# A change to a kernel

A Trainium2 kernel in raw Bass. Each change is traced through the code before it is run; then its result is given, and at the end why.

## The inputs

From the reference program:

~~~python
kernel_name = 'mk_flamingo_gated_d4_seqx_r8_b9ae39'
~~~

The reference program's inputs, by name, type and shape:

~~~text
x: float32 [8, 56, 128]
ctx_1024: float32 [8, 1500, 128]
mask_BxS2_ff1: float32 [8, 1500]
mask_BxS2_bk0: bool [8, 1500]
g_xattn: float32 [4]
g_ffn: float32 [4]
L0_xattn_wq: float32 [128, 128]
L0_xattn_wk: float32 [128, 128]
L0_xattn_wv: float32 [128, 128]
L0_xattn_ln_gamma: float32 [128]
L0_xattn_ln_beta: float32 [128]
L0_xattn_dense_w: float32 [128, 128]
L0_xattn_dense_b: float32 [128]
L0_ffn_w_gate: float32 [512, 128]
L0_ffn_w_up: float32 [512, 128]
L0_ffn_w_down: float32 [128, 512]
L1_xattn_q_w: float32 [128, 128]
L1_xattn_q_b: float32 [128]
L1_xattn_k_w: float32 [128, 128]
L1_xattn_k_b: float32 [128]
L1_xattn_v_w: float32 [128, 128]
L1_xattn_v_b: float32 [128]
L1_xattn_o_w: float32 [128, 128]
L1_xattn_o_b: float32 [128]
L1_ffn_router_w: float32 [16, 128]
L1_ffn_gate_up_w: float32 [16, 128, 256]
L1_ffn_down_w: float32 [16, 128, 128]
L1_ffn_shared_gate_w: float32 [256, 128]
L1_ffn_shared_up_w: float32 [256, 128]
L1_ffn_shared_down_w: float32 [128, 256]
L2_xattn_ln_x_w: float32 [128]
L2_xattn_ln_x_b: float32 [128]
L2_xattn_ln_l_w: float32 [128]
L2_xattn_ln_l_b: float32 [128]
L2_xattn_Wq: float32 [128, 512]
L2_xattn_Wkv: float32 [128, 1024]
L2_xattn_q_scale: float32 [64]
L2_xattn_k_scale: float32 [64]
L2_xattn_Wo: float32 [512, 128]
L2_xattn_ln_o_w: float32 [128]
L2_xattn_ln_o_b: float32 [128]
L2_ffn_w1: float32 [512, 128]
L2_ffn_b1: float32 [512]
L2_ffn_w2: float32 [128, 512]
L2_ffn_b2: float32 [128]
L2_ffn_gamma: float32 [128]
L2_ffn_beta: float32 [128]
L3_xattn_Wv: float32 [128, 128]
L3_xattn_Wk: float32 [128, 128]
L3_xattn_Wq: float32 [128, 128]
L3_xattn_Wo: float32 [128, 128]
L3_xattn_bo: float32 [128]
L3_ffn_gate_w: float32 [8, 128]
L3_ffn_gate_up_w: float32 [8, 1024, 128]
L3_ffn_down_w: float32 [8, 128, 512]
~~~

## The kernel

This version passes the check below. Parts that the changes do not touch are left out, as marked.

~~~python
from contextlib import ExitStack, contextmanager
import numpy as np
import concourse.bass as bass
from concourse import mybir
F32 = mybir.dt.float32
F16 = mybir.dt.float16
BF16 = mybir.dt.bfloat16
U8 = mybir.dt.uint8
ALU = mybir.AluOpType
ACT = mybir.ActivationFunctionType
AX = mybir.AxisListType
D = 128
B = 8
S = 56
N = B * S
NT = 4
TT = N // NT
# ... lines 18 to 21 left out
H16, HD16 = 16, 8
# ... lines 23 to 31 left out
for _name, _n in (("ident", D), ("blk", D), ("causal", S), ("cosq", N), ("sinq", N), ("cosk", N), ("sink", N),
                  ("rot", D), ("mean", D), ("hmask", 16), ("numA", 3 * D), ("denA", 3 * D),
# ... lines 34 to 37 left out
def constants():
# ... lines 39 to 43 left out
    put("ident", np.eye(D))
    put("blk", f[:, None] // HD16 == f[None, :] // HD16)
    causal = np.where(np.arange(S)[None, :] > np.arange(64)[:, None], NEG, 0.0)
    put("causal", np.concatenate([causal, causal]))
    half = HD16 // 2
# ... lines 49 to 52 left out
    put("sink", sin)
    put("cosq", cos * np.float32(HD16 ** -0.5))
    put("sinq", sin * np.float32(HD16 ** -0.5))
    rot = np.zeros((D, D))
    for i in f:
        if i % HD16 < half:
            rot[i + half, i] = -1.0
        else:
            rot[i - half, i] = 1.0
    put("rot", rot)
    put("mean", np.ones((D, D)))
    put("hmask", f[:, None] // HD16 == np.arange(16)[None, :])
    num_a, den_a = np.zeros((D, 3, D)), np.zeros((D, 3, D))
    num_b, den_b = np.zeros((D, 2, D)), np.zeros((D, 2, D))
    for g in range(4):
        for h in range(3):
            for d in range(HD16):
                num_a[32 * g + 8 * h + d, h, (3 * g + h) * 8 + d] = 1.0
                den_a[32 * g + 24, h, (3 * g + h) * 8 + d] = 1.0
    for g in range(2):
        for h in range(2):
            for d in range(HD16):
                num_b[32 * g + 8 * h + d, h, (12 + 2 * g + h) * 8 + d] = 1.0
                den_b[32 * g + 16, h, (12 + 2 * g + h) * 8 + d] = 1.0
    put("numA", num_a)
    put("denA", den_a)
    put("numB", num_b)
    put("denB", den_b)
    put("rank", np.tile(16.0 - np.arange(16), (D, 1)))
    put("gmask", f[:, None] // 32 == np.arange(4)[None, :])
    sel = np.zeros((D, 2, 4, D), np.float16)
    for g in range(4):
        for hh in range(4):
            for d in range(HD16):
                src = (4 * g + hh) * 8 + d
                sel[src, 0, g, 32 * hh + 8 + d] = 1.0
                sel[src, 0, g, 32 * hh + 16 + d] = 1.0
                sel[src, 1, g, 32 * hh + 24 + d] = 1.0
    pad = np.zeros((2, 8, C), np.float16)
    pad[0] = 1.0
    return c, sel, pad
A_LOADS = 8
N_LOADS = 14
# ... lines 96 to 105 stand in the diff
class Chain:
    def __init__(self, eng, sem):
        self.eng, self.sem, self.n, self.turns = eng, sem, 0, None
    def step(self, ins):
        ins.then_inc(self.sem, 1)
        self.n += 1
    def sync(self):
        self.eng.wait_ge(self.sem, self.n if self.turns is None else self.turns + self.n)
    def link(self, ins):
        self.step(ins)
        self.sync()
    @contextmanager
    def loop(self, i, per_turn, turns):
        before = self.n
        self.turns = i * per_turn
        yield
        assert self.n - before == per_turn, self.n - before
        self.turns = None
        self.n = before + per_turn * turns
class Count:
    def __init__(self, eng, sem):
        self.eng, self.sem, self.n = eng, sem, 0
    def next(self, k=1):
        self.n += k
        self.eng.wait_ge(self.sem, self.n)
def a_uses(b):
    return 0 if isinstance(b, int) and b == 0 else 21 * b - 12
def build(nc, io, out):
    ctx = ExitStack()
    with ctx:
        def sb(name, shape, dt=F32):
            return ctx.enter_context(nc.sbuf_tensor(name, shape, dt))[tuple(slice(0, n) for n in shape)]
        def sem(name):
            return ctx.enter_context(nc.semaphore(name))
# ... lines 140 to 143 left out
        d_att = nc.dram_tensor("d_att", (B, H16, S, HD16), F32).ap()
# ... lines 145 to 147 left out
        ps = ctx.enter_context(nc.psum_tensor("ps", [128, 8, 512], F32))
        cst = sb("cst", [D, CST_N])
        sel = sb("sel", [D, 2, 4, D], F16)
        vec = sb("vec", [D, len(V128), D])
# ... lines 152 to 180 left out
        def cs(name, rows=D):
            a, b = CST[name]
            return cst[0:rows, a:b]
        ident = cs("ident")
        def spread(name, rows=TT, n=NT):
            return vec[0:rows, V128.index(name), :].unsqueeze(1).broadcast_to([rows, n, D])
# ... lines 187 to 224 left out
        xT3 = carve([D, N])
# ... lines 226 to 242 left out
        kvt = carve([D, B, D])
# ... lines 244 to 246 left out
        c56 = carve([TT, NT, D])
        c56T = carve([D, N])
        k1T = carve([D, N])
        q1T = carve([D, N + 8])
        v1 = carve([S, B, H16, HD16 + 1])
        w_l1 = carve([D, 4, D])
        w_col1 = carve([D, 2])
# ... lines 254 to 296 left out
        at[0] = core_end
        h3 = [carve([D, 4, N]) for _ in range(2)]
        ld_c = [sem(f"context_loaded{i}") for i in range(2)]
        ld_a, ld_w = sem("first_weights_loaded"), sem("weights_loaded")
        a_ready, v3_ones = sem("first_weights_ready"), sem("l3_value_blocks_set")
        ld_x = sem("x_loaded")
        st = [sem(f"context_results_stored{i}") for i in range(2)]
        a_full, a_free = sem("act_banks_full"), sem("act_banks_free")
        d_full, d_free = sem("dve_banks_full"), sem("dve_banks_free")
        v3_free = sem("value_banks_free")
        wsum_in, wsum = sem("weight_sums_ready"), sem("weight_sums_summed")
        w_ready = sem("weights_ready")
        c_var, c_sd = sem("context_variance"), sem("context_deviation")
        c_hat, c_lned = sem("context_normalised"), sem("context_affine")
        l0_var, l0_sd = sem("l0_variance"), sem("l0_deviation")
        l0_kn, l0_kaff = sem("l0_keys_normalised"), sem("l0_keys_affine")
        l0_w, l0_rhs = sem("l0_value_weights"), sem("l0_rhs_ready")
        l0_kp = sem("l0_kprime_ready")
        k_hi_ready, cln_hi = sem("l3_k_hi_ready"), sem("context_hi_ready")
        qt_hi = sem("l2_queries_hi_ready")
        sq_used = sem("l2_squares_used")
        acc_full, acc_used = sem("kv_sums_full"), sem("kv_sums_used")
        rn_sq, rn_sd = sem("l2_key_squares"), sem("l2_key_norms")
        dve_s, pool_s, act_s = sem("dve_steps"), sem("pool_steps"), sem("act_steps")
        pe_passed = sem("tensor_waits_passed")
        operand, product = sem("operand_ready"), sem("product_ready")
        to_act, from_act = sem("act_input_ready"), sem("act_output_ready")
        ln_var, ln_rstd = sem("variance_ready"), sem("rstd_ready")
        ctx_done = sem("context_pass_done")
# ... lines 326 to 331 stand in the diff
        l1_o, l1_on, l1_ot = sem("l1_out"), sem("l1_out_normalised"), sem("l1_out_transposed")
        l1_done = sem("l1_pair_done")
        ex_ld = [sem(f"expert_loaded{i}") for i in range(2)]
        ex_gu, ex_act, ex_h = sem("expert_gate_up"), sem("expert_activated"), sem("expert_hidden")
        ex_dn, ex_w, ex_acc = sem("expert_down"), sem("expert_weighted"), sem("expert_added")
        ld_m = sem("layer_weights_loaded")
        st_m = sem("latents_stored")
        l2_ld = [sem(f"l2_loaded{i}") for i in range(2)]
        l2_s, l2_sc, l2_p, l2_pv = sem("l2_sim"), sem("l2_scaled"), sem("l2_probs"), sem("l2_pv_tile")
        l2_m = sem("l2_joined_matrices")
        ld_rn = sem("latent_key_norms_loaded")
        l2_zero = sem("l2_queries_zeroed")
        l2_on, l2_t, l2_done = sem("l2_out_normalised"), sem("l2_out_transposed"), sem("l2_batch_done")
        l3_ld = [[sem(f"l3_keys_loaded{i}_{u}") for u in range(3)] for i in range(2)]
        l3_ldv = [sem(f"l3_values_loaded{i}") for i in range(2)]
        l3_pad = sem("l3_pad_loaded")
        l3_q, l3_mx, l3_mxd = sem("l3_queries_ready"), sem("l3_max_sim"), sem("l3_max_done")
        l3_dg, l3_sh, l3_row = sem("l3_maxima_ready"), sem("l3_maxima_turned"), sem("l3_shift_rows_ready")
        l3_s, l3_p, l3_pv, l3_o = sem("l3_sim"), sem("l3_probs"), sem("l3_pv_tile"), sem("l3_out_copied")
        st_out = sem("out_stored")
        lat_ready, l3_free, out_ready = sem("latents_ready"), sem("l2_memory_free"), sem("out_ready")
        block = ctx.enter_context(nc.Block())
        def batch(t, b):
            names = "abcd"[:len(t.shape) - 2]
            return t[bass.ds(b, 1)].rearrange("o p " + " ".join(names) + " -> (o p) " + " ".join(names))
        k3_in = d_k3.rearrange("n g e (s d) c -> n s (g e) d c", s=3)
        @block.sync
        def _(sp):
            def load_context(b, p):
# ... lines 361 to 365 left out
            first = [(ident, io["cst"][:, 0:D]), (w_l0[:, 0, :], io["L0_wk"]), (w_l0[:, 1, :], io["L0_wv"]),
                     (w_k3, io["L3_wkT"]), (w_v3, io["L3_wvT"]),
                     (em, io["mask"].rearrange("b (p j) -> p b j", j=KT)), (w_k2, io["L2_wk"]),
                     (vec[:, 0:n_first, :], io["vec"][0:n_first].unsqueeze(0).broadcast_to([D, n_first, D]))]
            for dst, src in first:
                sp.dma_start(dst, src).then_inc(ld_a, 16)
            load_context(1, 1)
            rest = [(wraw, io["wquant"]), (cst[:, D:CST_N], io["cst"][:, D:CST_N]),
                    (vec[:, n_first:, :], io["vec"][n_first:].unsqueeze(0)
                     .broadcast_to([D, len(V128) - n_first, D])),
                    (sel, io["sel"]), (kmask, io["kmask"].rearrange("b (p j) -> p b j", j=KT)),
                    (w_q0, io["L0_wq"]), (w_d0, io["L0_wd"]), (w_r3, io["L3_router"]), (w_q3, io["L3_wqT"]),
                    (w_o3, io["L3_woT"]), (qks, io["qks"].unsqueeze(0).broadcast_to([D, 2, HD8])),
                    (b1v, io["b1"].unsqueeze(0).broadcast_to([D, FF])),
                    (gates, io["gates"].unsqueeze(0).broadcast_to([D, 8])),
                    (x, io["x"].rearrange("(t p) d -> p t d", p=TT))]
            for dst, src in rest:
                sp.dma_start(dst, src).then_inc(ld_w, 16)
# ... lines 384 to 404 left out
            for e in range(2):
                sp.dma_start(c56[S * e:S * e + S], io["ctx"].rearrange("(t e) s d -> e s t d", e=2)[e, 0:S])\
                    .then_inc(l1_ld, 16)
            sp.dma_start(w_l1, io["L1_w"]).then_inc(l1_ld, 16)
            sp.dma_start(w_col1, io["L1_cols"]).then_inc(l1_ld, 16)
            sp.dma_start(w_r1, io["L1_router"]).then_inc(l1_ld, 16)
            for dst, name in ((w_kT2, "L2_wkT"), (w_vT2, "L2_wvT"), (w_o2, "L2_wo"), (w_q2, "L2_wq"),
                              (qk_col, "qk_cols")):
                sp.dma_start(dst, io[name]).then_inc(ld_m, 16)
# ... lines 414 to 417 left out
            sp.wait_ge(l0_att, 1)
            sp.dma_start(d_att.rearrange("b h n e -> n (b h) e"), at0.rearrange("n b (h e) -> n (b h) e", h=H16))\
# ... lines 420 to 442 left out
            sp.wait_ge(ln_rstd, RSTD["latent_k"])
# ... lines 444 to 463 left out
            for p in range(2):
                for hh in range(4):
                    sp.dma_start(kst[p][32 * hh:32 * hh + 8],
                                 io["pad"][min(hh, 1)].unsqueeze(1).broadcast_to([8, 4, C])).then_inc(l3_pad, 16)
# ... lines 468 to 492 left out
        def _(pe):
            op = Count(pe, operand)
            def transposes(src, k):
                for t in range(NT):
                    last = pe.transpose(ps[0:D, k, TT * t:TT * t + TT], src[:, t, :], ident[0:TT, 0:TT])
                last.then_inc(product, 1)
            def by_tokens(srcT, w, k, cols=D):
# ... lines 500 to 502 left out
                mm.then_inc(product, 1)
# ... lines 504 to 523 left out
            def context(b, p, loads, first=False):
# ... lines 525 to 533 left out
                for u in range(3):
                    k = bank_a(b, u)
                    for j in range(4):
                        mm = pe.transpose(ps[0:D, k, KP * j:KP * j + KP], c_in[p][:, 4 * u + j, :],
                                          ident[0:KP, 0:KP])
# ... lines 539 to 559 left out
                                       start=True, stop=True)
                    mm.then_inc(d_full, 1)
                if first:
                    pe.wait_ge(wsum_in, 1)
                    pe.matmul(ps[0:D, 7, 0:5], cs("mean"), mw, start=True, stop=True).then_inc(wsum, 1)
                else:
                    l2_keys(b, 1 - p, 9)
                pe.wait_ge(c_lned, b + 1)
                for u in range(3):
                    k = bank_d(6 + u)
                    for j in range(4):
                        mm = pe.transpose(ps[0:D, k, KP * j:KP * j + KP], cln[p][:, 4 * u + j, :],
                                          ident[0:KP, 0:KP])
                    mm.then_inc(d_full, 1)
            context(0, 0, 1, first=True)
            with pe.Fori(0, B // 2 - 1) as i:
                context(2 * i + 1, 1, i + 1)
                context(2 * i + 2, 0, i + 2)
            context(B - 1, 1, B // 2)
            l0_sums(B - 1, 1)
            l2_keys(B, 1, 0)
            op.next()
            for b in range(B):
                mm = pe.transpose(ps[0:D, b // 4, D * (b % 4):D * (b % 4) + D], kv_all[:, b, 0:D], ident)
            mm.then_inc(product, 1)
            op.next()
            for b in range(B):
                mm = pe.matmul(ps[0:D, 2 + b // 4, D * (b % 4):D * (b % 4) + D], kvt[:, b, :], w_l0[:, 1, :],
                               start=True, stop=True)
# ... lines 589 to 596 stand in the diff
            for b in range(B):
                pe.matmul(ps[0:S, 6 + b // 4, D * (b % 4):D * (b % 4) + D], xT[:, S * b:S * b + S], kvm[:, b, :],
                          start=True, stop=True)
# ... lines 600 to 616 stand in the diff
            by_tokens(xT2, w_d0[:, :], 0)
            def quantised_ffn(first, n_first, second):
                op.next()
                zps = ps[0:D, 0, 0:256].bitcast(BF16)
                for t in range(NT):
                    mm = pe.transpose(zps[:, TT * t:TT * t + TT], zq[:, t, :], ident_h[0:TT, 0:TT])
                mm.then_inc(product, 1)
                op.next()
                for t in range(NT):
                    for m in range(n_first):
                        mm = pe.matmul(ps[0:TT, t + 4 * m, :], zqT[:, TT * t:TT * t + TT], wquant[:, first + m, :],
                                       start=True, stop=True)
                mm.then_inc(product, 1)
                op.next()
                for c in range(4):
                    hps = ps[0:D, c // 2, 256 * (c % 2):256 * (c % 2) + 256].bitcast(BF16)
                    for t in range(NT):
                        mm = pe.transpose(hps[:, TT * t:TT * t + TT], hq[:, t, D * c:D * c + D],
                                          ident_h[0:TT, 0:TT])
                mm.then_inc(product, 1)
                op.next()
                for t in range(NT):
                    for c in range(4):
                        mm = pe.matmul(ps[0:TT, 2, D * t:D * t + D], hqT[:, c, TT * t:TT * t + TT],
# ... lines 641 to 646 stand in the diff
            op.next()
            pe.matmul(ps[0:D, 1, 0:N], w_l1[:, 0, :], xT, start=True, stop=True).then_inc(product, 1)
            op.next()
            pe.matmul(ps[0:D, 2, 0:N], cs("rot"), q1T[:, 0:N], start=True, stop=True).then_inc(product, 1)
            op.next()
            def scores1(i):
                pe.wait_ge(l1_kq, i + 1)
                if i:
                    pe.wait_ge(l1_sr, i)
                for e in range(2):
                    at = (2 * i + e) * S
                    for half in range(2):
                        mm = pe.matmul(ps[64 * e:64 * e + 64, half, 0:8 * S], q1T[:, at:at + 64],
                                       kblk[i % 2][:, e, 8 * half:8 * half + 8, :].rearrange("p h s -> p (h s)"),
                                       start=True, stop=True)
                mm.then_inc(l1_s, 1)
            def turn_probs1(i):
                pe.wait_ge(l1_p, i + 1)
                for h in range(16):
                    mm = pe.transpose(ps[0:S, 2 + h // 4, D * (h % 4):D * (h % 4) + D], pr1[i % 2][:, h, :], ident)
                mm.then_inc(l1_t, 1)
            def out1(i):
                pe.wait_ge(l1_pt, i + 1)
                if i:
                    pe.wait_ge(l1_on, i)
                for e in range(2):
                    for h in range(16):
                        mm = pe.matmul(ps[64 * e:64 * e + 64, 6, 9 * h:9 * h + 9], pT1[:, h, 64 * e:64 * e + 64],
                                       v1[:, 2 * i + e, h, :], start=True, stop=True)
                mm.then_inc(l1_o, 1)
            def turn_out1(i):
                pe.wait_ge(l1_on, i + 1)
                if i:
                    pe.wait_ge(l1_done, i)
                pe.transpose(ps[0:D, 7, 0:D], o1, ident).then_inc(l1_ot, 1)
            scores1(0)
            for i in range(1, NT + 1):
                if i < NT:
                    scores1(i)
                if i > 1:
                    turn_out1(i - 2)
                turn_probs1(i - 1)
                out1(i - 1)
            turn_out1(NT - 1)
            pe.wait_ge(l1_done, NT)
            by_tokens(xT2, w_l1[:, 3, :], 0)
            pe.wait_ge(ld_m, 5 * 16)
            for h in range(H8):
                r, c = 64 * (h % 2), h // 2
                mm = pe.matmul(ps[0:D, 6 + h % 2, D * c:D * c + D], w_vT2[r:r + 64, c, :], w_o2[r:r + 64, c, :],
                               start=True, stop=True)
            mm.then_inc(l2_m, 1)
            op.next()
            transposes(z, 0)
            op.next()
# ... lines 702 to 711 left out
            def expert1(turn, s, more=True):
# ... lines 713 to 718 left out
                for t in range(NT):
                    mm = pe.matmul(ps[0:TT, 6 + s % 2, D * t:D * t + D],
                                   (xT2, xT3)[s % 2][:, TT * t:TT * t + TT], w1(s % G1, s // G1 % 2, 2),
# ... lines 722 to 733 left out
            for w in (w_q2, w_k2):
                for t in range(NT):
                    mm = pe.matmul(ps[0:TT, t if w is w_q2 else 4 + t, :], xT[:, TT * t:TT * t + TT], w,
                                   start=True, stop=True)
                    if w is w_q2 or t == NT - 1:
                        mm.then_inc(product, 1)
            op.next()
            for c in range(4):
                for t in range(NT):
                    mm = pe.transpose(ps[0:D, c, TT * t:TT * t + TT], big[:, t, D * c:D * c + D],
                                      ident[0:TT, 0:TT])
            mm.then_inc(product, 1)
            op.next()
            for h in range(H8):
                mm = pe.matmul(ps[0:D, (4 + h) % 8, 0:N], w_kT2[:, h // 2, :], qT2[:, h, :], start=True, stop=True)
                if h % 4 == 3:
                    mm.then_inc(product, 1)
# ... lines 751 to 761 left out
            def pv2(b, p, t):
                rows = KP if t < KT else S
                pe.wait_ge(l2_p, (KT + 1) * b + t + 3)
                for c in range(4):
                    dst = ps[0:TT, 4 + 2 * p, 129 * c:129 * c + 129] if c < 3 else ps[0:TT, 5 + 2 * p, 0:129]
                    mm = pe.matmul(dst, pexp[(t + p) % 2][0:rows, TT * c:TT * c + TT], cln_s[p][0:rows, t, :],
                                   start=(t == 0 and c in (0, 3)), stop=(t == KT), skip_group_check=True)
                mm.then_inc(l2_pv, 1)
            def turn2(b):
                pe.wait_ge(l2_on, b)
                pe.wait_ge(l2_done, b)
                for c in range(4):
                    mm = pe.transpose(ps[0:D, 2, TT * c:TT * c + TT], onrm[:, c, :], ident[0:TT, 0:TT])
# ... lines 775 to 796 left out
            mm.then_inc(product, 1)
# ... lines 798 to 801 left out
            pe.matmul(ps[0:D, 1, 0:N], w_q3[:, :], xT, start=True, stop=True).then_inc(product, 1)
# ... lines 803 to 806 left out
            mm.then_inc(product, 1)
# ... lines 808 to 816 left out
            def turn_maxima(bn):
                pe.wait_ge(l3_dg, bn + 1)
                pe.transpose(ps[0:8, MAX_BANKS[0], 0:TT], m3, ident[0:TT, 0:TT]).then_inc(l3_sh, 1)
# ... lines 820 to 868 left out
            for k, names in enumerate((("numA", "numB"), ("denA", "denB"))):
                parts = [(cs(names[0])[:, D * h:D * h + D], oA[:, :, h, :]) for h in range(3)]
                parts += [(cs(names[1], 64)[:, D * h:D * h + D], oB[:, :, h, :]) for h in range(2)]
# ... lines 872 to 874 left out
            mm.then_inc(product, 1)
# ... lines 876 to 908 left out
        def _(act):
# ... lines 910 to 925 left out
            def context(b, p, loads, first=False, more=True):
                for u in range(3):
                    k = bank_a(b, u)
                    act.copy(cT[p][:, 4 * u:4 * u + 4, :].rearrange("p j n -> p (j n)"), ps[0:D, k, 0:4 * KP])\
# ... lines 930 to 933 left out
                for u in range(3):
                    act.wait_ge(d_full, 9 * b + u + 1)
                    act.copy(k_hi[p][:, 500 * u:500 * u + 500], ps[0:D, 3 + u, 0:500]).then_inc(k_hi_ready, 1)
                act.wait_ge(l0_kn, b + 1)
                for u in range(6):
# ... lines 939 to 942 left out
                    act.copy(kraw[:, 2 * u:2 * u + 2, :], src[:, :, 0, :]).then_inc(a_free, 1)
                if first:
                    act.wait_ge(v3_ones, 4)
                for u in range(3):
                    act.wait_ge(d_full, 9 * b + 3 + u + 1)
                    src = ps[0:KP, 3 + u, :].rearrange("p (j n) -> p j n", j=4)
                    dst = v3[p][:, 4 * u:4 * u + 4, :]
                    act.copy(dst[:, :, 0:128].rearrange("p j (g c) -> p j g c", c=32)[:, :, :, 0:24],
                             src[:, :, 0:96].rearrange("p j (g c) -> p j g c", c=24))
                    act.copy(dst[:, :, 128:192].rearrange("p j (g c) -> p j g c", c=32)[:, :, :, 0:16],
                             src[:, :, 96:128].rearrange("p j (g c) -> p j g c", c=16))\
                        .then_inc(v3_free, 1)
                def deviations():
                    if more:
                        deviation(b + 1)
                    act.wait_ge(l0_var, b + 1)
                    act.activation(sm[:, 8, :], sm[:, 7, :], ACT.Sqrt).then_inc(l0_sd, 1)
                if first:
                    deviations()
                else:
                    l2_squares(b, 9, deviations)
                for u in range(3):
                    act.wait_ge(d_full, 9 * b + 6 + u + 1)
                    act.copy(clnT[p][:, 0, 500 * u:500 * u + 500], ps[0:D, 3 + u, 0:500]).then_inc(cln_hi, 1)
            context(0, 0, 1, first=True)
            with act.Fori(0, B // 2 - 1) as i:
                context(2 * i + 1, 1, i + 1)
                context(2 * i + 2, 0, i + 2)
            context(B - 1, 1, B // 2, more=False)
            l2_squares(B, 0)
            act.wait_ge(rn_sq, 1)
            rn_flat = rn[:, :, :, :].rearrange("p b t h -> p (b t h)")
# ... lines 975 to 980 stand in the diff
            def heads_joined1(i):
                act.wait_ge(l1_ot, i + 1)
                act.copy(xT2[:, 2 * i * S:2 * (i + 1) * S].rearrange("p (e s) -> p e s", e=2),
                         ps[0:D, 7, 0:D].rearrange("p (e s) -> p e s", e=2)[:, :, 0:S]).then_inc(l1_done, 1)
            for i in range(NT):
                act.wait_ge(l1_m, i + 1)
                if i > 1:
                    act.wait_ge(l1_t, i - 1)
                act.activation(pr1[i % 2], sc1[i % 2], ACT.Exp).then_inc(l1_p, 1)
                if i > 1:
                    heads_joined1(i - 2)
                act.wait_ge(l1_t, i + 1)
                if i:
                    act.wait_ge(l1_o, i)
                act.copy(pT1.rearrange("p (k h) n -> p k (h n)", k=4), ps[0:S, 2:6, :]).then_inc(l1_pt, 1)
            heads_joined1(NT - 2)
            heads_joined1(NT - 1)
            act.wait_ge(l2_m, 1)
            act.copy(m2.rearrange("p (c r) n -> p r c n", r=2),
                     ps[0:D, 6:8, :].rearrange("p r (c n) -> p r c n", c=4)).then_inc(l2_m, 1)
            def silu1(e, p):
                act.wait_ge(ex_gu, e + 1)
                act.activation(exs[p], ps[0:D, 2 + 2 * p, 0:N], ACT.Silu).then_inc(ex_act, 1)
            silu1(0, 0)
            silu1(1, 1)
            act.wait_ge(to_act, 1)
            act.activation(sm16[:, 6], sm16[:, 0], ACT.Sigmoid).then_inc(from_act, 1)
            with act.Fori(1, E1 // 2) as i:
                for p in range(2):
                    silu1(2 * i + p, p)
            for t in range(NT):
                act.wait_ge(product, PRODUCT["latent_q"] + t)
# ... lines 1013 to 1015 left out
            act.wait_ge(product, PRODUCT["latent_k"])
            for t in range(NT):
                act.activation(big3[:, t, :], ps[0:TT, 4 + t, :], ACT.Square).then_inc(from_act, 1)
            act.wait_ge(product, PRODUCT["latent_qT"])
            act.wait_ge(l2_zero, 1)
            act.copy(qT2[64:D, 1::2, :], ps[64:D, 0:4, 0:N]).then_inc(from_act, 1)
            for half in range(2):
                act.wait_ge(product, PRODUCT["queries2"] + half)
                for h in range(4 * half, 4 * half + 4):
                    act.copy(qtT[:, 0, h, :], ps[0:D, (4 + h) % 8, 0:N]).then_inc(qt_hi, 1)
            with act.Fori(0, B // 2) as i:
                for p in range(2):
                    b = 2 * i + p
                    for t in range(KT + 1):
# ... lines 1030 to 1033 left out
                        bias = kbias[:, bass.ds(b, 1), t] if t < KT else lbias[0:S, :]
                        act.activation(pexp[(t + p) % 2][0:rows], sscl[(t + p) % 2][0:rows], ACT.Exp, bias=bias)\
# ... lines 1036 to 1058 left out
        def _(pool):
# ... lines 1060 to 1071 left out
            with pool.Fori(0, B // 2) as i, ch.loop(i, 2 * 3, B // 2):
                for p in range(2):
# ... lines 1074 to 1076 left out
                    pool.tensor_tensor(cln[p], cln[p], spread("L2_xb", KP, KT), ALU.add).then_inc(c_lned, 1)
                    pool.wait_ge(l0_w, b + 1)
                    pool.wait_ge(acc_full, b + 1)
                    ch.step(pool.tensor_copy(rhs0[:, :, D:D + 1], em[:, bass.ds(b, 1), :].rearrange("p o j -> p (o j)")
                                             .unsqueeze(2)))
                    ch.step(pool.tensor_copy(rhs0[:, :, D + 1:D + 2], em2[:, bass.ds(b, 1), :]
                                             .rearrange("p o j -> p (o j)").unsqueeze(2)))
                    pool.tensor_tensor(rhs0[:, :, 0:D], c_in[p], sm[:, 11, 0:KT].unsqueeze(2)
                                       .broadcast_to([KP, KT, D]), ALU.mult).then_inc(l0_rhs, 1)
                    pool.wait_ge(l0_kn, b + 2)
                    pool.tensor_tensor(kn, kn, spread("L0_b", KP, KT), ALU.add).then_inc(l0_kaff, 1)
# ... lines 1088 to 1094 left out
            def key_blocks(i):
                for e in range(2):
                    at = (2 * i + e) * S
                    ins = pool.tensor_tensor(kblk[i % 2][:, e], k1T[:, at:at + S].unsqueeze(1)
                                             .broadcast_to([D, 16, S]), cs("hmask").unsqueeze(2)
                                             .broadcast_to([D, 16, S]), ALU.mult)
# ... lines 1101 to 1112 left out
            def add_expert(e, p):
                pool.wait_ge(ex_w, e + 3)
                pool.tensor_tensor(y2, y2, big[:, :, D * p:D * p + D], ALU.add).then_inc(ex_acc, 1)
# ... lines 1116 to 1131 left out
            with pool.Fori(0, B) as b:
                pool.tensor_tensor(qst3[:, bass.ds(b, 1)].rearrange("p o g h q -> p (o g) h q"),
                                   q3[:, :, bass.ds(b * S, S)].unsqueeze(2).broadcast_to([D, 4, 4, S]),
                                   gm4.unsqueeze(1).unsqueeze(3).broadcast_to([D, 4, 4, S]), ALU.mult)\
# ... lines 1136 to 1144 left out
        def _(dve):
            ch = Chain(dve, dve_s)
            product_in, act_in = Count(dve, product), Count(dve, from_act)
            rstd_in = Count(dve, ln_rstd)
            def tt(out, a, b, op):
                return dve.tensor_tensor(out, a, b, op)
            def over(col, shape):
                return col.unsqueeze(2).broadcast_to(shape)
            def signal(s, after=None):
                ch.sync()
                if after:
                    dve.wait_ge(operand, after)
                dve.nop().then_inc(s, 1)
            def layernorm(src, dst, eps, gain=None, bias=None):
# ... lines 1159 to 1164 left out
                dve.tensor_scalar(lnve, lnmv[:, :, 1], eps, None, ALU.add).then_inc(ln_var, 1)
                rstd_in.next()
                for t in range(NT):
                    ch.step(dve.tensor_scalar(dst[:, t, :], src[:, t, :], lnmv[:, t, 0:1], lnrs[:, t:t + 1],
                                              ALU.subtract, ALU.mult))
                ch.sync()
                if gain:
                    ch.link(tt(dst, dst, spread(gain), ALU.mult))
                    ch.link(tt(dst, dst, spread(bias), ALU.add))
            def residual(k, src):
                ch.link(dve.scalar_tensor_tensor(x[:, :, :], src, tg[0:TT, k:k + 1], x[:, :, :],
                                                 ALU.mult, ALU.add))
            def turned(dst, k):
                product_in.next()
                dve.tensor_copy(dst, ps[0:D, k, 0:N]).then_inc(operand, 1)
            def quantise(src, tmp, dst, scales):
# ... lines 1181 to 1187 left out
                for t in range(NT):
                    ch.step(dve.tensor_scalar(tmp[:, t, :], src[:, t, :], acol[:, 1, t:t + 1], MAGIC,
                                              ALU.mult, ALU.add))
                ch.sync()
                ch.link(dve.tensor_scalar(tmp, tmp, MAGIC, -128.0, ALU.subtract, ALU.max))
                dve.tensor_scalar(dst, tmp, 127.0, None, ALU.min).then_inc(operand, 1)
# ... lines 1194 to 1208 left out
            ch.link(dve.tensor_reduce(colv, w_l0, AX.X, ALU.add))
# ... lines 1210 to 1214 left out
            def scales_and_masks():
                dve.wait_ge(ld_w, N_LOADS * 16)
                dve.tensor_reduce(mw, wraw, AX.X, ALU.add, apply_absolute_value=True).then_inc(wsum_in, 1)
                ch.step(dve.tensor_copy(ident_h, ident))
                ch.step(dve.tensor_copy(gm4, cs("gmask")))
# ... lines 1220 to 1223 left out
                ch.link(dve.tensor_scalar(kbias, kbias, -1.0, -NEG, ALU.add, ALU.mult))
                ch.link(dve.tensor_scalar(kbias, kbias, lbias[0:KP, 0:1], None, ALU.add))
# ... lines 1226 to 1228 left out
                for m in range(5):
                    ch.step(dve.tensor_scalar(wraw[:, m, :], wraw[:, m, :], wscale[:, m:m + 1], MAGIC,
                                              ALU.mult, ALU.add))
# ... lines 1232 to 1238 left out
            def l2_norms(turn, first_use):
                for j in range(KT):
                    dve.wait_ge(a_free, a_uses(turn) + 3 + first_use + j + 1)
                    dve.tensor_reduce(rn[:, bass.ds(turn - 1, 1), j, :].rearrange("p o h -> p (o h)"),
                                      sqk[:, j % SQ, :].rearrange("p (h d) -> p h d", h=H8), AX.X, ALU.add)\
                        .then_inc(sq_used, 1)
            def statistics(b, p, loads):
# ... lines 1246 to 1250 left out
                ch.step(tt(sm[:, 0, 0:n], stat[:, :, 1], stat[:, :, 4], ALU.add))
                ch.step(tt(sm[:, 1, 0:n], stat[:, :, 1], stat[:, :, 4], ALU.subtract))
                ch.link(tt(sm[:, 2, 0:n], stat[:, :, 2], stat[:, :, 5], ALU.add))
                ch.step(dve.tensor_scalar(sm[:, 2, 0:n], sm[:, 2, 0:n], 1.0 / D, 1e-5, ALU.mult, ALU.add))
                ch.step(dve.tensor_scalar(sm[:, 3, 0:n], sm[:, 0, 0:n], 0.5, None, ALU.mult))
                ch.link(tt(sm[:, 1, 0:n], sm[:, 1, 0:n], sm[:, 1, 0:n], ALU.mult))
                dve.scalar_tensor_tensor(sm[:, 4, 0:n], sm[:, 1, 0:n], 0.25, sm[:, 2, 0:n],
                                         ALU.mult, ALU.add).then_inc(c_var, 1)
            def context(b, p, loads, first=False, more=True):
# ... lines 1260 to 1278 left out
                ch.link(dve.tensor_reduce(sm[:, 10, :].rearrange("p (j a) -> p j a", a=2), sq0, AX.X, ALU.add))
                dve.tensor_scalar(sm[:, 7, :], sm[:, 10, :], 1.0 / D, 1e-6, ALU.mult, ALU.add)\
# ... lines 1281 to 1297 left out
                dve.tensor_scalar(kpr, kn, 0.0, 1e-6, ALU.max, ALU.add).then_inc(l0_kp, 1)
# ... lines 1299 to 1312 left out
            rn_flat = rn[:, :, :, :].rearrange("p b t h -> p (b t h)")
            dve.tensor_scalar(rn_flat, rn_flat, 1e-24, None, ALU.max).then_inc(rn_sq, 1)
            dve.nop().then_inc(ctx_done, 1)
            dve.nop().then_inc(operand, 1)
            for p in range(2):
                dve.wait_ge(st[p], 96 * (B // 2 + 1))
            ch.link(dve.memset(nhalf, -0.5))
            layernorm(x, z, 1e-5)
            product_in.next()
            dve.tensor_copy(kvt.rearrange("p b n -> p (b n)"), ps[0:D, 0:2, :].rearrange("p k n -> p (k n)"))\
                .then_inc(operand, 1)
            signal(operand, after=OPERAND["kvt"])
            product_in.next()
            ch.link(tt(kvm, ps[0:D, 2:4, :].rearrange("p k (b n) -> p (k b) n", b=4), spread("L0_g", D, B), ALU.mult))
            for b in range(B):
                ch.step(dve.scalar_tensor_tensor(kvm[:, b, :], spread("L0_b", D, 1)[:, 0, :], kv_all[:, b, D + 1:D + 2],
                                                 kvm[:, b, :], ALU.mult, ALU.add))
            ch.sync()
            blk = cs("blk").unsqueeze(1).broadcast_to([D, B, D])
            ch.step(tt(kvm, kvm, blk, ALU.mult))
            ch.step(tt(ksm, cs("hmask").unsqueeze(1).broadcast_to([D, B, 16]),
                       kv_all[:, :, D:D + 1].broadcast_to([D, B, 16]), ALU.mult))
            turned(xT, 4)
            product_in.next()
            ch.link(dve.tensor_copy(y.rearrange("p t n -> p (t n)"), ps[0:TT, 5, :]))
            layernorm(y, y2, 1e-6, "L0_g", "L0_b")
            dve.tensor_scalar(y2, y2, 0.0, 1e-6, ALU.max, ALU.add).then_inc(operand, 1)
            turned(xT, 4)
            product_in.next()
            ch.link(dve.tensor_scalar(rd0, ps[0:S, 5, 0:D].rearrange("p (b h) -> p b h", b=B), 1e-6, None, ALU.add))
# ... lines 1343 to 1360 stand in the diff
            product_in.next()
            ch.link(tt(y, ps[0:TT, 0, :].rearrange("p (t n) -> p t n", t=NT), spread("L0_db"), ALU.add))
            layernorm(y, y, 1e-6, "L0_g", "L0_b")
            act_in.next()
            residual(0, y)
            layernorm(x, z, 1e-5)
            quantise(z, y, zq, ((2, 0), (3, 1)))
            product_in.next()
            dve.tensor_copy(zqT, ps[0:D, 0, 0:256].bitcast(BF16)[:, 0:N]).then_inc(operand, 1)
            product_in.next()
            for t in range(NT):
                act_in.next()
                ch.step(dve.scalar_tensor_tensor(big2[:, t, :], ps[0:TT, 4 + t, :], acol[:, 3, t:t + 1],
                                                 big[:, t, :], ALU.mult, ALU.mult))
            ch.sync()
            def down(scale_row, bias=None):
                for c in range(4):
                    if c == 0:
                        product_in.next()
                    ins = dve.tensor_copy(hqT[:, c, :], ps[0:D, c // 2, 256 * (c % 2):256 * (c % 2) + 256]
                                          .bitcast(BF16)[:, 0:N])
                    if c < 3:
                        ch.step(ins)
                ins.then_inc(operand, 1)
                product_in.next()
                for t in range(NT):
                    src = ps[0:TT, 2, D * t:D * t + D]
                    if bias:
                        ch.step(dve.scalar_tensor_tensor(y[:, t, :], src, acol[:, scale_row, t:t + 1],
                                                         spread(bias)[:, t, :], ALU.mult, ALU.add))
# ... lines 1391 to 1397 left out
            signal(operand)
            turned(xT, 0)
            product_in.next()
            q1 = q1T[:, 0:N]
            dve.tensor_scalar(q1, ps[0:D, 1, 0:N], w_col1[:, 0:1], None, ALU.add).then_inc(operand, 1)
            product_in.next()
            ch.step(tt(xT3, ps[0:D, 2, 0:N], cs("sinq"), ALU.mult))
            ch.link(tt(q1, q1, cs("cosq"), ALU.mult))
            tt(q1, q1, xT3, ALU.add).then_inc(operand, 1)
            def shift1(i):
# ... lines 1408 to 1411 left out
                tt(sc.rearrange("p (k h) s -> p k h s", k=2), ps[:, 0:2, 0:8 * S]
                   .rearrange("p k (h s) -> p k h s", h=8),
                   cs("causal").unsqueeze(1).unsqueeze(1).broadcast_to([D, 2, 8, S]), ALU.add).then_inc(l1_sr, 1)
# ... lines 1415 to 1417 left out
            def normalise1(i):
# ... lines 1419 to 1421 left out
                src = ps[:, 6, 0:H16 * (HD16 + 1)].rearrange("p (h d) -> p h d", h=H16)
                ch.link(dve.reciprocal(m1[:, 1, :], src[:, :, HD16]))
                tt(o1.rearrange("p (h d) -> p h d", h=H16), src[:, :, 0:HD16],
                   over(m1[:, 1, :], [D, H16, HD16]), ALU.mult).then_inc(l1_on, 1)
# ... lines 1426 to 1433 left out
            product_in.next()
            ch.link(tt(y, ps[0:TT, 0, :].rearrange("p (t n) -> p t n", t=NT), spread("L1_ob"), ALU.add))
            residual(1, y)
            def top2(v, n, low):
                rank = cs("rank", TT)[:, 0:n].unsqueeze(1).broadcast_to([TT, NT, n])
                for k in range(2):
# ... lines 1440 to 1445 left out
                    if k == 0:
                        ch.link(dve.scalar_tensor_tensor(v[:, 1], v[:, 3], low, src, ALU.mult, ALU.add))
                ch.link(tt(v[:, 5], v[:, 3], v[:, 4], ALU.add))
            layernorm(x, z, 1e-5)
            signal(operand)
            turned(xT, 0)
            product_in.next()
            dve.tensor_copy(sm16[:, 0], ps[0:TT, 1, 0:64].rearrange("p (t n) -> p t n", t=NT)).then_inc(to_act, 1)
            def hidden1(e, p):
                dve.wait_ge(ex_act, e + 1)
                tt((xT2, xT3)[p], ps[0:D, 3 + 2 * p, 0:N], exs[p], ALU.mult).then_inc(ex_h, 1)
            def weigh(e, p, weight, first):
                dve.wait_ge(ex_dn, first + e + 1)
                dve.wait_ge(ex_acc, first + e + 1)
                tt(big[:, :, D * p:D * p + D], ps[0:TT, 6 + p, :].rearrange("p (t n) -> p t n", t=NT),
                   weight.broadcast_to([TT, NT, D]), ALU.mult).then_inc(ex_w, 1)
# ... lines 1462 to 1487 left out
            dve.nop().then_inc(operand, 1)
            for p in range(2):
                ch.step(dve.memset(cln_s[p][:, :, D:D + 1], 1.0))
            product_in.next()
            dve.tensor_copy(xT, ps[0:D, 0, 0:N]).then_inc(operand, 1)
            dve.wait_ge(operand, OPERAND["latentsT"])
# ... lines 1494 to 1496 left out
            product_in.next(4)
            act_in.next(4)
            ch.link(dve.tensor_reduce(qss[:, 0, :], big2.rearrange("p t (h d) -> p (t h) d", h=H8), AX.X, ALU.add))
# ... lines 1500 to 1503 left out
            tt(bigf, ps[0:TT, 0:4, :].rearrange("p t (h d) -> p (t h) d", h=H8),
               over(qss[:, 2, :], [TT, NT * H8, HD8]), ALU.mult).then_inc(operand, 1)
            product_in.next(2)
# ... lines 1507 to 1509 left out
            signal(operand)
            for h in range(H8):
                if h % 4 == 0:
                    product_in.next()
                dve.wait_ge(qt_hi, h + 1)
                ch.step(tt(qtT[:, 1, h, :], ps[0:D, (4 + h) % 8, 0:N], qtT[:, 0, h, :], ALU.subtract))
            signal(operand)
# ... lines 1517 to 1539 left out
            def batch2(b, p, first=False):
                for t in range(KT + 1):
# ... lines 1542 to 1544 left out
                    if first and t == 1:
                        ch.link(dve.tensor_reduce(qss[:, 1, :], big3.rearrange("p t (h d) -> p (t h) d", h=H8),
                                                  AX.X, ALU.add))
# ... lines 1548 to 1560 left out
            product_in.next()
# ... lines 1562 to 1568 left out
            product_in.next()
            dve.tensor_copy(zqT, ps[0:D, 0, 0:256].bitcast(BF16)[:, 0:N]).then_inc(operand, 1)
            product_in.next()
            for t in range(NT):
                dve.scalar_tensor_tensor(big[:, t, :], ps[0:TT, t, :], acol[:, 2, t:t + 1], b1v[0:TT, :],
                                         ALU.mult, ALU.add).then_inc(to_act, 1)
# ... lines 1575 to 1579 left out
            signal(operand)
            turned(xT, 0)
            product_in.next()
            ch.link(dve.tensor_scalar(xT2, ps[0:D, 1, 0:N], float(D) ** -0.5, None, ALU.mult))
            ch.link(dve.tensor_copy(q_hi, xT2))
            tt(q_lo, xT2, q_hi, ALU.subtract).then_inc(operand, 1)
            product_in.next()
            ch.step(dve.tensor_copy(q3, ps[0:D, 0:4, 0:N]))
            signal(l3_free)
            def maxima(bn):
# ... lines 1590 to 1596 left out
                tt(qst3[0:8, bass.ds(bn, 1)].rearrange("p o g (a h) q -> p (o g a) (h q)", a=2),
                   ps[0:8, MAX_BANKS[0], 0:TT].unsqueeze(1).broadcast_to([8, 8, TT]),
                   over(ident[0:8, 0:8], [8, 8, TT]), ALU.mult).then_inc(l3_row, 1)
# ... lines 1600 to 1613 left out
            product_in.next()
            ch.link(dve.reciprocal(xT3, ps[0:D, 1, 0:N]))
            tt(xT2, ps[0:D, 0, 0:N], xT3, ALU.mult).then_inc(operand, 1)
            product_in.next()
            ch.link(tt(y, ps[0:TT, 2, :].rearrange("p (t n) -> p t n", t=NT), spread("L3_bo"), ALU.add))
            residual(3, y)
            layernorm(x, z, 1e-5)
            signal(operand)
            turned(xT, 0)
            product_in.next()
# ... lines 1624 to 1637 left out
            ch.link(dve.tensor_reduce(acol[:, 0, :], sm8[:, 5], AX.X, ALU.add))
# ... lines 1639 to 1648 left out
def kernel(**inputs):
# ... lines 1650 to 1660 left out
    io = {
# ... lines 1662 to 1665 left out
        "vec": np.stack([a[n] for n in (
# ... lines 1667 to 1710 left out
~~~

## The check

Each version is built for the chip and then run in the instruction-level simulator with its race detector on. The run must end, and the outputs must be finite and agree with the reference within bounds. A version can fail by a data race, a semaphore race, a deadlock, NaN or inf, wrong values, a read of memory that it has not written, or a refusal by the build. The simulator fills memory that was never written with NaN and refuses most reads of bytes that still belong to an earlier tile.

## Change 1, to the kernel above

~~~diff
--- before.py
+++ after.py
@@ -96,10 +96,10 @@
 L1_LOADS = 5
 SQ = 6
 G1 = 3
-PRODUCT = {"ffn0_in": 13, "latent_q": 23, "latent_k": 27, "latent_qT": 28, "queries2": 29}
+PRODUCT = {"ffn0_in": 10, "latent_q": 20, "latent_k": 24, "latent_qT": 25, "queries2": 26}
 RSTD = {"latent_k": 9}
 MAX_BANKS = (4, 5, 7)
-OPERAND = {"kvt": 2, "latentsT": 21}
+OPERAND = {"kvt": 2, "latentsT": 19}
 V128 = ["L0_g", "L0_b", "L2_xw", "L2_xb", "L0_db", "L1_vb", "L1_ob", "L2_lw", "L2_lb", "L2_ow", "L2_ob",
         "L2f_b2", "L2f_g", "L2f_be", "L3_bo"]
 V64 = ["qs", "ks"]
@@ -326,6 +326,7 @@
         l0_att = sem("l0_attention_ready")
         l0_st, l0_ld = sem("l0_attention_stored"), sem("l0_attention_loaded")
         l1_ld = sem("l1_loaded")
+        l1_kv, l1_ak = sem("l1_keys_values_products"), sem("l1_keys_values_copied")
         l1_k, l1_sr = sem("l1_keys_ready"), sem("l1_scores_read")
         l1_kq, l1_s, l1_m = sem("l1_key_blocks"), sem("l1_scores"), sem("l1_shifted")
         l1_p, l1_t, l1_pt = sem("l1_probs"), sem("l1_probs_transposed"), sem("l1_probsT_ready")
@@ -589,8 +590,14 @@
             mm.then_inc(product, 1)
             op.next()
             transposes(z, 4)
+            pe.wait_ge(l1_ld, L1_LOADS * 16)
+            for t in range(NT):
+                last = pe.transpose(ps[0:D, 0, TT * t:TT * t + TT], c56[:, t, :], ident[0:TT, 0:TT])
+            last.then_inc(l1_kv, 1)
             op.next()
             by_tokens(xT, w_q0[:, :], 5)
+            pe.wait_ge(l1_ak, 1)
+            pe.matmul(ps[0:D, 1, 0:N], w_l1[:, 1, :], c56T, start=True, stop=True).then_inc(l1_kv, 1)
             op.next()
             transposes(y2, 4)
             op.next()
@@ -600,17 +607,13 @@
                 mm = pe.matmul(ps[0:S, 5, 16 * b:16 * b + 16], xT[:, S * b:S * b + S], ksm[:, b, :],
                                start=True, stop=True)
             mm.then_inc(product, 1)
-            pe.wait_ge(l1_ld, L1_LOADS * 16)
-            transposes(c56, 0)
-            op.next()
-            pe.matmul(ps[0:D, 1, 0:N], w_l1[:, 1, :], c56T, start=True, stop=True).then_inc(product, 1)
-            op.next()
-            pe.matmul(ps[0:D, 2, 0:N], cs("rot"), k1T, start=True, stop=True)
-            pe.wait_ge(l0_att, 1)
+            pe.wait_ge(l1_ak, 2)
+            pe.matmul(ps[0:D, 0, 0:N], cs("rot"), k1T, start=True, stop=True).then_inc(l1_kv, 1)
             for b in range(B):
-                mm = pe.matmul(ps[0:S, 6 + b // 4, D * (b % 4):D * (b % 4) + D], c56T[:, S * b:S * b + S],
-                               w_l1[:, 2, :], start=True, stop=True)
-            mm.then_inc(product, 1)
+                dst = ps[0:S, 2 + b // 4, D * (b % 4):D * (b % 4) + D]
+                pe.matmul(dst, c56T[:, S * b:S * b + S], w_l1[:, 2, :], start=True, stop=False)
+                mm = pe.matmul(dst, cs("mean", 1)[:, 0:S], vec[0:1, V128.index("L1_vb"), :], start=False, stop=True)
+            mm.then_inc(l1_kv, 1)
             pe.wait_ge(l0_ld, 16)
             transposes(y2, 4)
             op.next()
@@ -641,6 +644,7 @@
                                        wquant[:, second, D * c:D * c + D], start=(c == 0), stop=(c == 3))
                 mm.then_inc(product, 1)
             pe.wait_ge(w_ready, 1)
+            pe.wait_ge(l1_ak, 3)
             quantised_ffn(0, 2, 2)
             op.next()
             transposes(z, 0)
@@ -975,6 +979,13 @@
             act.activation(rn_flat, rn_flat, ACT.Sqrt).then_inc(rn_sd, 1)
             act.wait_ge(ld_w, N_LOADS * 16)
             act.activation(tg[:, :], gates[:, :], ACT.Tanh).then_inc(from_act, 1)
+            act.wait_ge(l1_kv, 1)
+            act.copy(c56T, ps[0:D, 0, 0:N]).then_inc(l1_ak, 1)
+            act.wait_ge(l1_kv, 2)
+            act.activation(k1T, ps[0:D, 1, 0:N], ACT.Identity, bias=w_col1[:, 1:2]).then_inc(l1_ak, 1)
+            act.wait_ge(l1_kv, 4)
+            act.copy(v1[:, :, :, 0:HD16], ps[0:S, 2:4, :].rearrange("p k (b h d) -> p (k b) h d", b=4, h=H16))\
+                .then_inc(l1_ak, 1)
             act.wait_ge(product, PRODUCT["ffn0_in"])
             for t in range(NT):
                 act.activation(big[:, t, :], ps[0:TT, t, :], ACT.Silu, scale=acol[:, 2, t:t + 1]).then_inc(from_act, 1)
@@ -1343,18 +1354,10 @@
             ch.link(dve.reciprocal(rd0, rd0))
             tt(at0.rearrange("p b (h e) -> p (b h) e", h=16), ps[0:S, 6:8, :].rearrange("p k (h e) -> p (k h) e", e=8),
                over(rd0.rearrange("p b h -> p (b h)"), [S, D, 8]), ALU.mult).then_inc(l0_att, 1)
-            turned(c56T, 0)
-            product_in.next()
-            dve.tensor_scalar(k1T, ps[0:D, 1, 0:N], w_col1[:, 1:2], None, ALU.add).then_inc(operand, 1)
-            product_in.next()
-            ch.step(tt(xT3, ps[0:D, 2, 0:N], cs("sink"), ALU.mult))
+            dve.wait_ge(l1_kv, 3)
+            ch.step(tt(xT3, ps[0:D, 0, 0:N], cs("sink"), ALU.mult))
             ch.link(tt(k1T, k1T, cs("cosk"), ALU.mult))
             tt(k1T, k1T, xT3, ALU.add).then_inc(l1_k, 1)
-            for k in range(2):
-                ch.step(tt(v1[:, 4 * k:4 * k + 4, :, 0:HD16],
-                           ps[0:S, 6 + k, :].rearrange("p (b h d) -> p b h d", b=4, h=H16),
-                           vec[0:S, V128.index("L1_vb"), :].rearrange("p (h d) -> p h d", h=H16).unsqueeze(1)
-                           .broadcast_to([S, 4, H16, HD16]), ALU.add))
             ch.step(dve.memset(v1[:, :, :, HD16:HD16 + 1], 1.0))
             ch.step(dve.memset(q1T[:, N:N + 8], 0.0))
             turned(xT2, 4)
~~~

### Trace

1. Hunks in order.
 - Constants: the five `PRODUCT` entries drop by 3 and `OPERAND["latentsT"]` drops from 21 to 19.
 - Semaphores: new `l1_kv` and `l1_ak`.
 - PE, first part: the c56 transposes go to bank 0 after `transposes(z, 4)`; the key matmul goes to bank 1 after `by_tokens(xT, w_q0[:, :], 5)`.
 - PE, second part: the old block (banks 0, 1, 2, 6, 7, two `op.next()`, the `l0_att` wait) goes. Rot goes to bank 0. Values go to banks 2 and 3, with a one-row bias matmul.
 - PE, FFN: `pe.wait_ge(l1_ak, 3)` before `quantised_ffn`.
 - ACT: three evacuations, into `c56T`, `k1T` and `v1`.
 - DVE: three `product` waits, two `operand` increments and the `v1` additions go; a wait `l1_kv >= 3` is added, and the rotary product reads bank 0.

2. Does the `product` count still match? Removed on PE: c56 transposes, key matmul, value matmul, so 3 (rot had none of its own). Removed on DVE: one inside `turned(c56T, 0)` and two explicit, so 3. Recount to `ffn0_in`: kv_all 1, kvt 2, z 3, w_q0 4, y2 5, ksm 6, reloaded y2 7, w_d0 8, zq 9, FFN in 10. This equals the constant. The later entries shift by the same 3.

3. `operand`: the increments on `c56T` and `k1T` are gone, as are two PE `op.next()`. On DVE: nop 1, kvt 2, signal 3, xT 4, y2 5, xT 6, then `turned(xT2, 4)` is 7. PE has made six `op.next()` through the ksm matmuls, and its next, after the reloaded `transposes(y2, 4)`, asks for 7. It pairs with the right increment. `latentsT` moves by exactly 2, to 19. The counts agree.

4. `l1_kv` is raised only by PE: transposes 1, keys 2, rot 3, values 4. The Trainium skill's TensorE page states that matmuls start and complete in program order, so each threshold names one event. `l1_ak` is raised only by ACT: c56T 1, k1T 2, v1 3. No second engine can satisfy either wait.

5. Can the waits form a cycle? PE needs `l1_ld` at 5*16; SP issues five such loads (two for c56, then w_l1, w_col1, w_r1) ahead of its `sp.wait_ge(l0_att, 1)`. The SP waits in lines 384 to 404 are left out; no printed line makes these loads depend on a later PE result. ACT reaches `l1_kv >= 1` after `rn_sq`, which DVE raises before `operand` 1, and after `ld_w`. Then PE 1, ACT 1, PE 2, ACT 2, PE 3 and 4, ACT 3. None needs `l0_att`. DVE at `l1_kv >= 3` needs only that chain, because PE has already issued ksm, which supplied DVE's preceding `product`. ACT now blocks longer before `ffn0_in`; does DVE need ACT meanwhile? `act_in.next()` before `residual(0, y)` is met by the earlier Tanh. The layernorms do go through `ln_var` and `ln_rstd`, but ACT's printed lines from Tanh straight to `ffn0_in` raise no `ln_rstd`, so that service is not ACT's. No cycle shows.

6. Banks 0 and 1 at first reuse: DVE read `ps[0:D, 0:2, :]` into kvt and raised `operand` to 2. PE is past operand 3 when the c56 transposes begin, so both banks are free. Rot rewrites bank 0 after `l1_ak >= 2`, beyond ACT's read of bank 0. Bank 1 is read by ACT before `l1_ak` 2, and PE next writes it in the FFN, after `l1_ak >= 3`.

7. Banks 2 and 3: DVE reads the kvm product through `ch.link(tt(kvm, ps[0:D, 2:4, :]...` before its xT increment, operand 4. The value matmuls follow op 6. ACT reads 2:4 while PE may write bank 4 and then bank 0, with `by_tokens(xT2, w_d0[:, :], 0)`; those are other banks. `quantised_ffn` touches 2 and 3 only after `l1_ak >= 3`.

8. Is bank 0 overwritten by that `by_tokens` while DVE still reads rot? DVE's `ch.step(tt(xT3, ps[0:D, 0, 0:N]...` is covered by the sync in the following `ch.link`, before `turned(xT2, 4)` raises operand 7, which PE awaits. Closed. DVE reading bank 0 runs beside PE writes to 2 and 3 only.

9. Removing the PE wait on `l0_att`: it guarded banks 6 and 7, which DVE reads for `at0`. PE next writes them in the FFN (`t + 4 * m`), after `l0_ld >= 16`, whose DMA path follows SP's `l0_att` wait, and after later operands. Still ordered.

10. The accumulation: each b does `start=True, stop=False` with K=128, then at once `start=False, stop=True` with K=1 into the same `dst`. The Trainium skill's PSUM page says a `first_mm` clears the whole bank's bits on the quadrants written, not the data. Next b's start clears finished groups only; no two groups are open together. The bit for this `dst` is set when its second matmul arrives, so it adds. `cs("mean", 1)[:, 0:S]` is [1, 56] of ones, from `np.ones((D, D))`; the rhs is [1, 128] of `L1_vb`, broadcast to every row by the load. Both start at partition 0, and the product is the bias on 56 rows. PE sees those loads through `wsum_in`, raised by DVE after the full `ld_w` wait (`ld_a` holds the first load group, sent earlier and used by the context pass). The values equal the old addition.

11. ACT operands: ACT may read PSUM, and `w_col1[:, 1:2]` is a [128, 1] pointer bias, loaded under `l1_ld`, which PE awaited before `l1_kv` 1. Identity gives in + bias, as the old ADD did. For `v1`: source (k b) merges, as 512 = 4 * 128, giving [56, 8, 16, 8]; the destination slice has the same shape.

12. `k1T`: ACT writes it, PE reads it after `l1_ak >= 2`, DVE rewrites it only after rot completes (`l1_kv >= 3`). `xT3` is synced before the sum, and `l1_k` is still raised. `c56T` is written after its transposes and read by PE after `l1_ak >= 1`.

13. `v1`: does DVE's unsynchronised `memset(v1[:, :, :, HD16:HD16 + 1])` race with ACT's copy? ACT writes elements 0 to 7 of each nine, DVE element 8; 4-byte words in SBUF, no shared byte. The passing expert loop already interleaves Pool and DVE on alternating column blocks of `big`. PE's `v1` reads follow `l1_ak >= 3` for ACT's part, and the DVE part keeps its later syncs.

14. Earlier writes to carved memory: could `c56T`, `k1T` or `v1` still hold something live? The carve order is c56, c56T, k1T, q1T, v1, w_l1, w_col1, all printed with no reset between. They lie between buffers that SP already fills by `l1_ld`, which PE awaits. Also, DVE waits `st[p]` for the context stores before kvt, so before operand 2. Lines carving neighbours are left out; nothing printed puts a live L0 buffer there.

15. Weighing: counts match, each bank reuse has a wait, and the new accumulation opens and closes one group at a time. The riskiest new access is rot reusing bank 0 and its later overwrite by `by_tokens`; `pe.wait_ge(l1_ak, 2)` and operand 7 close it. Residual risk is in the left-out SP waits and memory carving. The forecast is a pass.

Verdict before the run: it passes the check (chance of passing: 87 in 100).

### Result

The version passed the check.

## Why change 1 passed

A near version failed with a data race:

~~~text
PsumBankConflict: PSUM bank conflict (core 0): PE WRITE(ps) and the earlier Activation READ(ps) both use PSUM bank 2, partitions 0-31, and nothing orders them: the earlier instruction is Activation instruction #333 and engine PE is only synchronized with Activation instructions through #332.
Prior Instruction I-4509 : ACT TensorCopy wait:S[l1_keys_values_products]>=4 out=[dt.float32@arena_set+17704:[[35100, 56], [9, 128], [1, 8]]] in=[dt.float32@ps_set+1024:[[4096, 56], [1, 1024]]]  update:S[l1_keys_values_copied]++1
[cut]
~~~

From that version to this one:

~~~diff
--- before.py
+++ after.py
@@ -645,4 +645,5 @@
                 mm.then_inc(product, 1)
             pe.wait_ge(w_ready, 1)
+            pe.wait_ge(l1_ak, 3)
             quantised_ffn(0, 2, 2)
             op.next()
@@ -671,6 +672,4 @@
             def out1(i):
                 pe.wait_ge(l1_pt, i + 1)
-                if i == 0:
-                    pe.wait_ge(l1_ak, 3)
                 if i:
                     pe.wait_ge(l1_on, i)
~~~

The place most open to a break is the reuse of PSUM banks 2 and 3. PE puts the value products there, `ps[0:S, 2 + b // 4, ...]`, and ACT reads both with `act.copy(v1[:, :, :, 0:HD16], ps[0:S, 2:4, :]...)`. The FFN then writes `ps[0:TT, t + 4 * m, :]`, which is bank 2 at t = 2, m = 0. In ACT's order the copy comes before `act.wait_ge(product, PRODUCT["ffn0_in"])`, but that wait holds ACT, not PE.

`pe.wait_ge(l1_ak, 3)` before `quantised_ffn(0, 2, 2)` keeps PE back until the copy is complete. The near version had that wait only in `out1(0)`, after the FFN. Its message names ACT's read in I-4509, which waits for `l1_keys_values_products` >= 4, and says PE is synchronised only through ACT #332, with the copy being #333. The PE instruction is cut; it is likely the t = 2 FFN matmul.

Moving the wait earlier still covers the `v1` reads in `out1`, later on the same queue. The deciding rule, from the message and the Trainium skill's PSUM page, is that two engines on one bank and quadrant must be ordered. The page says the chip does not arbitrate and raises `PSUM_COLLISION`; no chip run is shown.

The trace in hindsight. The forecast was right. Step 7 decided it: `quantised_ffn` touches banks 2 and 3 "only after `l1_ak >= 3`", which is the line the near version lacked at that point. Step 8 is false in "runs beside PE writes to 2 and 3 only": after `l0_ld` reaches 16, `transposes(y2, 4)` can also write bank 4 during DVE's read of bank 0. That is harmless, being another bank. Step 15 ranks rot's reuse of bank 0 as the riskiest new access; the near version broke instead at the reuse of banks 2 and 3, which step 7 had covered. The recounts hold: `ffn0_in` 10, `latentsT` 19, PE's next operand 7. Steps 5, 9 and 14 rested partly on left-out SP lines or carving; the pass settles their deadlock and memory doubts for the simulator.

To carry over. When a PSUM read moves to another engine, find the first later PE write to each bank read, and check that PE waits for that read's completion before the write, not merely before using the copied data.
